# A change to a kernel

A Trainium2 kernel in Tile for eight cores. Each change is traced through the code before it is run; then its result is given, and at the end why.

## The inputs

From the reference program:

~~~python
kernel_name = 'mk_adj_preln_d2_adj_r2_bc7299'
~~~

The reference program's inputs, by name, type and shape, before any split over the cores:

~~~text
x: bfloat16 [128, 128, 256]
adj: bfloat16 [128, 128]
L0_gnn_b: bfloat16 [128]
L1_gnn_w_qkv: bfloat16 [256, 768]
L1_gnn_w_proj: bfloat16 [256, 256]
L1_gnn_b_proj: bfloat16 [256]
L1_gnn_ln_gamma: bfloat16 [256]
L1_gnn_ln_beta: bfloat16 [256]
~~~

## The kernel

This version passes the check below.

~~~python
from concourse import mybir
from concourse.libnrt import PhysicalAddress, logical_to_physical_core_id
from concourse.kernels.custom_comms.operand import get_peer_info
from concourse.masks import make_identity
ALU = mybir.AluOpType
AF = mybir.ActivationFunctionType
AX = mybir.AxisListType
ET = mybir.EngineType
BF = mybir.dt.bfloat16
F32 = mybir.dt.float32
NP = 8
EPS = 1e-5
NEG = -1e30
SAFE = 56.0
SCALE = 32 ** -0.5
def input_shard_spec():
    return {"x": (("core_a", "core_b", "hbm"), None, None)}
def kernel(tc, ins, outs):
    nc = tc.nc
    x, out = ins["x"], outs[0]
    v, s, g, t, sp = nc.vector, nc.scalar, nc.gpsimd, nc.tensor, nc.sync
    from contextlib import ExitStack
    with ExitStack() as es:
        cp = es.enter_context(tc.sbuf_pool(name="const", bufs=1))
        ap = es.enter_context(tc.sbuf_pool(name="acts", bufs=1))
        wp = es.enter_context(tc.sbuf_pool(name="work", bufs=4))
        ps = es.enter_context(tc.psum_pool(name="ps", bufs=8))
        X = [ap.tile([128, 2, 256], BF, name=f"X{k}") for k in range(NP)]
        res = [ap.tile([128, 2, 256], BF, name=f"res{k}") for k in range(NP)]
        gat = [ap.tile([128, 8, 2, 256], BF, name=f"gat{k}") for k in range(NP)]
        def load_x(k, eng):
            eng.dma_start(out=X[k][:], in_=x[2 * k:2 * k + 2].rearrange("b n f -> n b f"))
        adj = cp.tile([128, 128], BF, name="adj")
        wq = cp.tile([128, 2, 768], BF, name="wq")
        wpj = cp.tile([128, 2, 256], BF, name="wpj")
        bpj = cp.tile([128, 256], BF, name="bpj")
        gam = cp.tile([128, 256], BF, name="gam")
        bet = cp.tile([128, 256], BF, name="bet")
        b0 = cp.tile([128, 1], BF, name="b0")
        load_x(0, sp)
        s.dma_start(out=adj[:], in_=ins["adj"][:, :])
        s.dma_start(out=wq[:], in_=ins["L1_gnn_w_qkv"].rearrange("(k p) c -> p k c", p=128))
        load_x(1, sp)
        sp.dma_start(out=b0[:], in_=ins["L0_gnn_b"][:].unsqueeze(1))
        s.dma_start(out=wpj[:], in_=ins["L1_gnn_w_proj"].rearrange("(k p) c -> p k c", p=128))
        for tl, nm in ((bpj, "L1_gnn_b_proj"), (gam, "L1_gnn_ln_gamma"), (bet, "L1_gnn_ln_beta")):
            sp.dma_start(out=tl[:], in_=ins[nm][:].unsqueeze(0).broadcast_to((128, 256)))
        for k in range(2, NP):
            load_x(k, sp)
        s.preload_act_table_set("natural_log_exp_and_others")
        ident = cp.tile([128, 128], BF, name="ident")
        make_identity(nc, ident[:])
        epst = cp.tile([128, 1], F32, name="epst")
        g.memset(epst[:], EPS)
        adjT = cp.tile([128, 128], BF, name="adjT")
        pt = ps.tile([128, 128], BF, name="pt", tag="ps")
        t.transpose(pt[:], adj[:], ident[:])
        v.tensor_copy(adjT[:], pt[:])
        maskT = cp.tile([128, 128], BF, name="maskT")
        v.tensor_scalar(out=maskT[:], in0=adjT[:], scalar1=0.0, scalar2=None, op0=ALU.not_equal)
        b0f = cp.tile([128, 1], F32, name="b0f")
        v.tensor_copy(b0f[:], b0[:])
        W2 = cp.tile([128, 2, 512], BF, name="W2")
        wsum = cp.tile([128, 3], F32, name="wsum")
        v.tensor_reduce(out=wsum[:, 0:2], in_=wpj[:], op=ALU.add, axis=AX.X)
        v.tensor_reduce(out=wsum[:, 2:3], in_=bpj[:], op=ALU.add, axis=AX.X)
        v.tensor_scalar(out=wsum[:], in0=wsum[:], scalar1=1.0 / 256, scalar2=None, op0=ALU.mult)
        for k in range(2):
            v.tensor_scalar(out=W2[:, k, 0:256], in0=wpj[:, k], scalar1=wsum[:, k:k + 1], scalar2=None, op0=ALU.subtract)
            v.tensor_copy(W2[:, k, 256:512], wpj[:, k])
        crow = cp.tile([128, 512], BF, name="crow")
        v.tensor_scalar(out=crow[:, 0:256], in0=bpj[:], scalar1=wsum[:, 2:3], scalar2=None, op0=ALU.subtract)
        v.tensor_tensor(out=crow[:, 256:512], in0=bpj[:], in1=bet[:], op=ALU.add)
        V = [cp.tile([128, 2, 8, 33], BF, name=f"V{i}") for i in range(4)]
        for i in range(4):
            g.memset(V[i][:, :, :, 32:33], 1.0)
        flag = safety_flag(nc, cp, ps, wq)
        nmask = cp.tile([128, 128], F32, name="nmask")
        v.tensor_scalar(out=nmask[:], in0=adj[:], scalar1=0.0, scalar2=NEG, op0=ALU.is_equal, op1=ALU.mult)
        C = dict(nmask=nmask, wq=wq, adjT=adjT, maskT=maskT, ident=ident, b0f=b0f, W2=W2, crow=crow, gam=gam, epst=epst)
        with tc.collective(replica_groups=[list(range(8))], shared_outs=[q[:] for q in gat], sems=NP) as cc:
            D = [dict(X=X[k], res=res[k], V=V[k % 4]) for k in range(NP)]
            A = (nc, wp, ps, C)
            def at(f, k):
                if 0 <= k < NP:
                    f(*A, D[k])
            at(f_stats, 0)
            at(f_y, 0)
            at(f_stats, 1)
            with tc.manual_schedule(engines={ET.PE, ET.DVE, ET.Activation, ET.Pool}):
                for i in range(-2, NP + 2):
                    at(b_stt, i - 2)
                    at(m_scores, i)
                    at(f_qk, i + 1)
                    at(b_pv, i - 1)
                    at(f_va, i + 1)
                    at(b_ot, i - 1)
                    at(f_hT, i + 2)
                    at(b_proj, i - 1)
                    at(f_amax, i + 1)
                    at(f_y, i + 3)
                    at(f_stats, i + 4)
                    if i - 2 >= 0:
                        exchange(nc, tc, cc, i - 2, res[i - 2], gat[i - 2], gat, out)
        unsafe = nc.values_load(flag[0:1, 0:1], min_val=0, max_val=1)
        with tc.If(unsafe != 0):
            for k in range(NP):
                for f in (f_stats, f_y, f_hT, f_qk, f_va, f_amax, m_scores_max, b_pv, b_ot, b_proj, b_stt):
                    f(*A, D[k])
            with tc.collective(replica_groups=[list(range(8))], shared_outs=[q[:] for q in gat], sems=NP) as cc:
                for k in range(NP):
                    exchange(nc, tc, cc, k, res[k], gat[k], gat, out)
def safety_flag(nc, cp, ps, wq):
    v, g, t = nc.vector, nc.gpsimd, nc.tensor
    blk = cp.tile([128, 4, 32], BF, name="blk")
    g.memset(blk[:], 1.0)
    g.affine_select(out=blk[:], in_=blk[:], pattern=[[-32, 4], [0, 32]], base=0, channel_multiplier=1, compare_op=ALU.is_ge, fill=0.0)
    g.affine_select(out=blk[:], in_=blk[:], pattern=[[32, 4], [0, 32]], base=31, channel_multiplier=-1, compare_op=ALU.is_ge, fill=0.0)
    pg = ps.tile([128, 4, 128], F32, name="pg", tag="ps")
    for i in range(4):
        for k in range(2):
            t.matmul(pg[:, i], lhsT=wq[:, k, i * 128:(i + 1) * 128], rhs=wq[:, k, i * 128:(i + 1) * 128], start=(k == 0), stop=(k == 1))
    G = cp.tile([128, 4, 128], BF, name="G")
    v.tensor_tensor(out=G[:], in0=pg[:], in1=blk[:].rearrange("p a b -> p (a b)").unsqueeze(1).broadcast_to((128, 4, 128)), op=ALU.mult)
    pp = ps.tile([128, 2, 128], F32, name="pp", tag="ps")
    for i in range(2):
        t.matmul(pp[:, i], lhsT=G[:, 2 + i], rhs=G[:, i], start=True, stop=True)
    sq = cp.tile([128, 2, 128], F32, name="sq")
    rows = cp.tile([128, 2], F32, name="rows")
    for i in range(2):
        nc.scalar.activation(sq[:, i], pp[:, i], AF.Square, accum_out=rows[:, i:i + 1])
    rowb = cp.tile([128, 2], BF, name="rowb")
    v.tensor_copy(rowb[:], rows[:])
    ph = ps.tile([1, 2, 4], F32, name="ph", tag="ps")
    for i in range(2):
        t.matmul(ph[:, i], lhsT=rowb[:, i:i + 1], rhs=blk[:, :, 0], start=True, stop=True)
    okf = cp.tile([1, 8], F32, name="okf")
    v.tensor_scalar(out=okf[:], in0=ph[:].rearrange("p a b -> p (a b)"), scalar1=(SAFE / (256 * SCALE)) ** 4, scalar2=None, op0=ALU.is_le)
    okm = cp.tile([1, 1], F32, name="okm")
    v.tensor_reduce(out=okm[:], in_=okf[:], op=ALU.min, axis=AX.X)
    flag = cp.tile([1, 1], mybir.dt.int32, name="flag")
    v.tensor_scalar(out=flag[:], in0=okm[:], scalar1=-1.0, scalar2=1.0, op0=ALU.mult, op1=ALU.add)
    return flag
def m_scores_max(nc, wp, ps, C, d):
    s, v, t = nc.scalar, nc.vector, nc.tensor
    QK = d["QK"]
    P = d["P"] = [wp.tile([128, 4, 128], BF, name=f"P{i}") for i in range(4)]
    for j in range(4):
        S = ps.tile([128, 4, 128], F32, name="S", tag="ps")
        for b in range(2):
            for m in range(2):
                t.matmul(S[:, b * 2 + m], lhsT=QK[32 * j:32 * j + 32, 0, m, b * 128:(b + 1) * 128],
                         rhs=QK[32 * j:32 * j + 32, 1, m, b * 128:(b + 1) * 128], start=True, stop=True)
        Sm = wp.tile([128, 4, 128], F32, name="Sm")
        v.tensor_tensor(out=Sm[:], in0=S[:], in1=C["nmask"][:].unsqueeze(1).broadcast_to((128, 4, 128)), op=ALU.add)
        mx = wp.tile([128, 4], F32, name="mx")
        v.tensor_reduce(out=mx[:], in_=Sm[:], op=ALU.max, axis=AX.X)
        v.tensor_tensor(out=Sm[:], in0=Sm[:], in1=mx[:].unsqueeze(2).broadcast_to((128, 4, 128)), op=ALU.subtract)
        E = wp.tile([128, 4, 128], BF, name="E")
        s.activation(E[:], Sm[:], AF.Exp, scale=SCALE)
        pe = ps.tile([128, 4, 128], BF, name="pe", tag="ps")
        for i in range(4):
            t.transpose(pe[:, i], E[:, i], C["ident"][:])
        v.tensor_copy(P[j][:], pe[:])
def f_stats(nc, wp, ps, C, d):
    v, s = nc.vector, nc.scalar
    X = d["X"]
    st = wp.tile([128, 2, 6], F32, name="st")
    mv = d["mv"] = wp.tile([128, 2, 2], F32, name="mv")
    for b in range(2):
        v.bn_stats(out=st[:, b], in_=X[:, b])
    for b in range(2):
        v.bn_aggr(out=mv[:, b], in_=st[:, b])
    rs1 = d["rs1"] = wp.tile([128, 2], F32, name="rs1")
    s.activation(rs1[:], mv[:, :, 1], AF.Ln, bias=C["epst"][:])
    s.activation(rs1[:], rs1[:], AF.Exp, scale=-0.5)
def f_y(nc, wp, ps, C, d):
    v = nc.vector
    X, mv, rs1 = d["X"], d["mv"], d["rs1"]
    h = d["h"] = wp.tile([128, 2, 256], BF, name="h")
    for b in range(2):
        v.tensor_scalar(out=h[:, b], in0=X[:, b], scalar1=mv[:, b, 0:1], scalar2=rs1[:, b:b + 1], op0=ALU.subtract, op1=ALU.mult)
    v.tensor_scalar(out=h[:], in0=h[:], scalar1=0.0, scalar2=None, op0=ALU.max)
def f_hT(nc, wp, ps, C, d):
    s, t = nc.scalar, nc.tensor
    pT = ps.tile([128, 2, 2, 128], BF, name="pT", tag="ps")
    for k in range(2):
        for b in range(2):
            t.transpose(pT[:, k, b], d["h"][:, b, k * 128:(k + 1) * 128], C["ident"][:])
    hT = d["hT"] = wp.tile([128, 2, 256], BF, name="hT")
    s.copy(hT[:], pT[:].rearrange("p k b n -> p k (b n)"))
def f_qk(nc, wp, ps, C, d):
    s, t = nc.scalar, nc.tensor
    wq, hT = C["wq"], d["hT"]
    QK = d["QK"] = wp.tile([128, 2, 2, 256], BF, name="QK")
    for w in range(2):
        pq = ps.tile([128, 2, 256], F32, name="pq", tag="ps")
        for m in range(2):
            c = w * 256 + m * 128
            for k in range(2):
                t.matmul(pq[:, m], lhsT=wq[:, k, c:c + 128], rhs=hT[:, k], start=(k == 0), stop=(k == 1))
        s.copy(QK[:, w], pq[:])
def f_va(nc, wp, ps, C, d):
    s, t = nc.scalar, nc.tensor
    wq, hT, V, h = C["wq"], d["hT"], d["V"], d["h"]
    pv = ps.tile([128, 2, 256], F32, name="pv", tag="ps")
    for b in range(2):
        for k in range(2):
            t.matmul(pv[:, b], lhsT=hT[:, k, b * 128:(b + 1) * 128], rhs=wq[:, k, 512:768], start=(k == 0), stop=(k == 1))
    s.copy(V[:, :, :, 0:32], pv[:].rearrange("p b (h d) -> p b h d", d=32))
    pa = d["pa"] = ps.tile([128, 2, 256], F32, name="pa", tag="ps")
    t.matmul(pa[:].rearrange("p b f -> p (b f)"), lhsT=C["adjT"][:], rhs=h[:].rearrange("p b f -> p (b f)"), start=True, stop=True)
def f_amax(nc, wp, ps, C, d):
    v = nc.vector
    r = d["r"] = wp.tile([128, 2], F32, name="r")
    v.tensor_reduce(out=r[:], in_=d["pa"][:], op=ALU.max, axis=AX.X)
    v.tensor_scalar(out=r[:], in0=r[:], scalar1=C["b0f"][:], scalar2=0.0, op0=ALU.add, op1=ALU.max)
def m_scores(nc, wp, ps, C, d):
    s, g, t = nc.scalar, nc.gpsimd, nc.tensor
    QK = d["QK"]
    ST = [ps.tile([128, 4, 128], F32, name=f"ST{i}", tag="ps") for i in range(4)]
    for b in range(2):
        for m in range(2):
            for j in range(4):
                t.matmul(ST[j][:, b * 2 + m], lhsT=QK[32 * j:32 * j + 32, 1, m, b * 128:(b + 1) * 128],
                         rhs=QK[32 * j:32 * j + 32, 0, m, b * 128:(b + 1) * 128], start=True, stop=True)
    P = d["P"] = [wp.tile([128, 4, 128], BF, name=f"P{i}") for i in range(4)]
    for i in range(4):
        s.activation(P[i][:], ST[i][:], AF.Exp, scale=SCALE)
        g.tensor_tensor(out=P[i][:], in0=P[i][:], in1=C["maskT"][:].unsqueeze(1).broadcast_to((128, 4, 128)), op=ALU.mult)
def b_pv(nc, wp, ps, C, d):
    v, t = nc.vector, nc.tensor
    P, V = d["P"], d["V"]
    On = d["On"] = wp.tile([128, 2, 256], BF, name="On")
    for b in range(2):
        po = ps.tile([128, 8, 33], F32, name="po", tag="ps")
        for j in range(4):
            for m in range(2):
                hh = m * 4 + j
                t.matmul(po[:, hh], lhsT=P[j][:, b * 2 + m], rhs=V[:, b, hh], start=True, stop=True)
        rc = wp.tile([128, 8], F32, name="rc")
        v.reciprocal(rc[:], po[:, :, 32])
        v.tensor_tensor(out=On[:, b].rearrange("p (h d) -> p h d", d=32), in0=po[:, :, 0:32], in1=rc[:].unsqueeze(2).broadcast_to((128, 8, 32)), op=ALU.mult)
def b_ot(nc, wp, ps, C, d):
    v, t = nc.vector, nc.tensor
    On = d["On"]
    pOT = ps.tile([128, 2, 2, 128], BF, name="pOT", tag="ps")
    for b in range(2):
        for k in range(2):
            t.transpose(pOT[:, k, b], On[:, b, k * 128:(k + 1) * 128], C["ident"][:])
    OT = d["OT"] = wp.tile([128, 2, 256], BF, name="OT")
    v.tensor_copy(OT[:], pOT[:].rearrange("p k b n -> p k (b n)"))
def b_proj(nc, wp, ps, C, d):
    s, t = nc.scalar, nc.tensor
    OT, X = d["OT"], d["X"]
    ident = C["ident"]
    ss = wp.tile([128, 2], F32, name="ss")
    pj = d["pj"] = []
    for b in range(2):
        p = ps.tile([128, 512], F32, name="pj", tag="ps")
        pj.append(p)
        t.matmul(p[:], lhsT=ident[:], rhs=C["crow"][:], start=True, stop=False)
        t.matmul(p[:, 256:512], lhsT=ident[:], rhs=X[:, b], start=False, stop=False)
    for b in range(2):
        p = pj[b]
        for k in range(2):
            t.matmul(p[:], lhsT=OT[:, k, b * 128:(b + 1) * 128], rhs=C["W2"][:, k], start=False, stop=(k == 1))
        junk = wp.tile([128, 256], BF, name="junk")
        s.activation(junk[:], p[:, 0:256], AF.Square, accum_out=ss[:, b:b + 1])
    rs2 = d["rs2"] = wp.tile([128, 2], F32, name="rs2")
    s.activation(rs2[:], ss[:], AF.Ln, scale=1.0 / 256, bias=C["epst"][:])
    s.activation(rs2[:], rs2[:], AF.Exp, scale=-0.5)
def b_stt(nc, wp, ps, C, d):
    v = nc.vector
    pj, rs2, r, res = d["pj"], d["rs2"], d["r"], d["res"]
    u = wp.tile([128, 2, 256], BF, name="u")
    for b in range(2):
        v.scalar_tensor_tensor(out=u[:, b], in0=pj[b][:, 0:256], scalar=rs2[:, b:b + 1], in1=C["gam"][:], op0=ALU.mult, op1=ALU.mult)
    for b in range(2):
        v.scalar_tensor_tensor(out=res[:, b], in0=pj[b][:, 256:512], scalar=r[:, b:b + 1], in1=u[:, b], op0=ALU.add, op1=ALU.add)
def exchange(nc, tc, cc, k, res, gk, gat, out):
    for arm in tc.SwitchCoreId([ET.Pool, ET.SP], n=128):
        rank = arm.logical % 8
        node = arm.node_id_4
        dst = PhysicalAddress.from_phys(logical_to_physical_core_id(arm.logical - rank, node), node_id=node)
        if rank != 0:
            cc.remote_dma(gk[:, rank], res[:], remote_sem=cc.sems[k], pid=dst.pnc, routing_id=dst.rid,
                          dma_engine_mask=get_peer_info(arm.pa, dst).peer_dma_mask)
        else:
            if k == 0:
                cc.wait_entry_barrier(synchronizes=[gk[:]])
            tot = 0
            for q in range(1, 8):
                src = PhysicalAddress.from_phys(logical_to_physical_core_id(arm.logical + q, node), node_id=node)
                tot += get_peer_info(src, dst).peer_dma_mask.bit_count()
            nc.sync.dma_start(out=out[2 * k:2 * k + 2].rearrange("b n f -> n b f"), in_=res[:])
            cc.wait_inc(cc.sems[k], tot, acquire=[gk[:]])
            for q in range(1, 8):
                o = q * 16 + 2 * k
                nc.sync.dma_start(out=out[o:o + 2].rearrange("b n f -> n b f"), in_=gk[:, q])
~~~

## The check

Each version is built for the chip and then run in the instruction-level simulator with its race detector on. The run must end, and the outputs must be finite and agree with the reference within bounds. A version can fail by a data race, a semaphore race, a deadlock, NaN or inf, wrong values, a read of memory that it has not written, or a refusal by the build. The simulator fills memory that was never written with NaN and refuses most reads of bytes that still belong to an earlier tile. Tile gives a tile its slot at its first write; tiles of one tag take their slots in the order in which the code first writes them, while other ready work may be reordered; a deadlock over slots is found when the kernel is built.

## Change 1, to the kernel above

~~~diff
--- before.py
+++ after.py
@@ -28,6 +28,7 @@
         X = [ap.tile([128, 2, 256], BF, name=f"X{k}") for k in range(NP)]
         res = [ap.tile([128, 2, 256], BF, name=f"res{k}") for k in range(NP)]
         gat = [ap.tile([128, 8, 2, 256], BF, name=f"gat{k}") for k in range(NP)]
+        gatS = ap.tile([128, 8, 16, 256], BF, name="gatS")
         def load_x(k, eng):
             eng.dma_start(out=X[k][:], in_=x[2 * k:2 * k + 2].rearrange("b n f -> n b f"))
         adj = cp.tile([128, 128], BF, name="adj")
@@ -78,7 +79,7 @@
         nmask = cp.tile([128, 128], F32, name="nmask")
         v.tensor_scalar(out=nmask[:], in0=adj[:], scalar1=0.0, scalar2=NEG, op0=ALU.is_equal, op1=ALU.mult)
         C = dict(nmask=nmask, wq=wq, adjT=adjT, maskT=maskT, ident=ident, b0f=b0f, W2=W2, crow=crow, gam=gam, epst=epst)
-        with tc.collective(replica_groups=[list(range(8))], shared_outs=[q[:] for q in gat], sems=NP) as cc:
+        with tc.collective(replica_groups=[list(range(8))], shared_outs=[q[:] for q in gat] + [gatS[:]], sems=NP + 1) as cc:
             D = [dict(X=X[k], res=res[k], V=V[k % 4]) for k in range(NP)]
             A = (nc, wp, ps, C)
             def at(f, k):
@@ -101,15 +102,14 @@
                     at(f_y, i + 3)
                     at(f_stats, i + 4)
                     if i - 2 >= 0:
-                        exchange(nc, tc, cc, i - 2, res[i - 2], gat[i - 2], gat, out)
-        unsafe = nc.values_load(flag[0:1, 0:1], min_val=0, max_val=1)
-        with tc.If(unsafe != 0):
-            for k in range(NP):
-                for f in (f_stats, f_y, f_hT, f_qk, f_va, f_amax, m_scores_max, b_pv, b_ot, b_proj, b_stt):
-                    f(*A, D[k])
-            with tc.collective(replica_groups=[list(range(8))], shared_outs=[q[:] for q in gat], sems=NP) as cc:
+                        exchange(nc, tc, cc, i - 2, [res[i - 2]], gat[i - 2], out, 2 * i - 4)
+            unsafe = nc.values_load(flag[0:1, 0:1], min_val=0, max_val=1)
+            with tc.If(unsafe != 0):
                 for k in range(NP):
-                    exchange(nc, tc, cc, k, res[k], gat[k], gat, out)
+                    d = dict(X=X[k], res=res[k], V=V[k % 4])
+                    for f in (f_stats, f_y, f_hT, f_qk, f_va, f_amax, m_scores_max, b_pv, b_ot, b_proj, b_stt):
+                        f(*A, d)
+                exchange(nc, tc, cc, NP, res, gatS, out, 0)
 def safety_flag(nc, cp, ps, wq):
     v, g, t = nc.vector, nc.gpsimd, nc.tensor
     blk = cp.tile([128, 4, 32], BF, name="blk")
@@ -151,12 +151,12 @@
             for m in range(2):
                 t.matmul(S[:, b * 2 + m], lhsT=QK[32 * j:32 * j + 32, 0, m, b * 128:(b + 1) * 128],
                          rhs=QK[32 * j:32 * j + 32, 1, m, b * 128:(b + 1) * 128], start=True, stop=True)
-        Sm = wp.tile([128, 4, 128], F32, name="Sm")
+        Sm = wp.tile([128, 4, 128], F32, name="Sm", bufs=1)
         v.tensor_tensor(out=Sm[:], in0=S[:], in1=C["nmask"][:].unsqueeze(1).broadcast_to((128, 4, 128)), op=ALU.add)
-        mx = wp.tile([128, 4], F32, name="mx")
+        mx = wp.tile([128, 4], F32, name="mx", bufs=1)
         v.tensor_reduce(out=mx[:], in_=Sm[:], op=ALU.max, axis=AX.X)
         v.tensor_tensor(out=Sm[:], in0=Sm[:], in1=mx[:].unsqueeze(2).broadcast_to((128, 4, 128)), op=ALU.subtract)
-        E = wp.tile([128, 4, 128], BF, name="E")
+        E = wp.tile([128, 4, 128], BF, name="E", bufs=1)
         s.activation(E[:], Sm[:], AF.Exp, scale=SCALE)
         pe = ps.tile([128, 4, 128], BF, name="pe", tag="ps")
         for i in range(4):
@@ -265,7 +265,7 @@
         p = pj[b]
         for k in range(2):
             t.matmul(p[:], lhsT=OT[:, k, b * 128:(b + 1) * 128], rhs=C["W2"][:, k], start=False, stop=(k == 1))
-        junk = wp.tile([128, 256], BF, name="junk")
+        junk = wp.tile([128, 256], BF, name="junk", bufs=1)
         s.activation(junk[:], p[:, 0:256], AF.Square, accum_out=ss[:, b:b + 1])
     rs2 = d["rs2"] = wp.tile([128, 2], F32, name="rs2")
     s.activation(rs2[:], ss[:], AF.Ln, scale=1.0 / 256, bias=C["epst"][:])
@@ -273,19 +273,21 @@
 def b_stt(nc, wp, ps, C, d):
     v = nc.vector
     pj, rs2, r, res = d["pj"], d["rs2"], d["r"], d["res"]
-    u = wp.tile([128, 2, 256], BF, name="u")
+    u = wp.tile([128, 2, 256], BF, name="u", bufs=2)
     for b in range(2):
         v.scalar_tensor_tensor(out=u[:, b], in0=pj[b][:, 0:256], scalar=rs2[:, b:b + 1], in1=C["gam"][:], op0=ALU.mult, op1=ALU.mult)
     for b in range(2):
         v.scalar_tensor_tensor(out=res[:, b], in0=pj[b][:, 256:512], scalar=r[:, b:b + 1], in1=u[:, b], op0=ALU.add, op1=ALU.add)
-def exchange(nc, tc, cc, k, res, gk, gat, out):
+def exchange(nc, tc, cc, k, res, gk, out, at):
+    n = 2 * len(res)
     for arm in tc.SwitchCoreId([ET.Pool, ET.SP], n=128):
         rank = arm.logical % 8
         node = arm.node_id_4
         dst = PhysicalAddress.from_phys(logical_to_physical_core_id(arm.logical - rank, node), node_id=node)
         if rank != 0:
-            cc.remote_dma(gk[:, rank], res[:], remote_sem=cc.sems[k], pid=dst.pnc, routing_id=dst.rid,
-                          dma_engine_mask=get_peer_info(arm.pa, dst).peer_dma_mask)
+            for i, q in enumerate(res):
+                cc.remote_dma(gk[:, rank, 2 * i:2 * i + 2], q[:], remote_sem=cc.sems[k], pid=dst.pnc, routing_id=dst.rid,
+                              dma_engine_mask=get_peer_info(arm.pa, dst).peer_dma_mask)
         else:
             if k == 0:
                 cc.wait_entry_barrier(synchronizes=[gk[:]])
@@ -293,8 +295,9 @@
             for q in range(1, 8):
                 src = PhysicalAddress.from_phys(logical_to_physical_core_id(arm.logical + q, node), node_id=node)
                 tot += get_peer_info(src, dst).peer_dma_mask.bit_count()
-            nc.sync.dma_start(out=out[2 * k:2 * k + 2].rearrange("b n f -> n b f"), in_=res[:])
-            cc.wait_inc(cc.sems[k], tot, acquire=[gk[:]])
+            for i, q in enumerate(res):
+                nc.sync.dma_start(out=out[at + 2 * i:at + 2 * i + 2].rearrange("b n f -> n b f"), in_=q[:])
+            cc.wait_inc(cc.sems[k], tot * len(res), acquire=[gk[:]])
             for q in range(1, 8):
-                o = q * 16 + 2 * k
-                nc.sync.dma_start(out=out[o:o + 2].rearrange("b n f -> n b f"), in_=gk[:, q])
+                o = q * 16 + at
+                nc.sync.dma_start(out=out[o:o + n].rearrange("b n f -> n b f"), in_=gk[:, q])
~~~

### Trace

1. The diff, in order:
 - `gatS` is a new `acts` tile `[128, 8, 16, 256]` in BF, 65536 bytes per partition.
 - The collective gains `gatS[:]` in `shared_outs`, and `sems` goes from 8 to 9.
 - The main `exchange` call passes a one-element list and `at = 2 * i - 4`.
 - The `values_load` and `tc.If` move inside the first collective. The second collective is gone, a fresh `d` is built per k, and one `exchange` with `k = NP` follows the loop.
 - `Sm`, `mx`, `E` and `junk` drop from 4 slots to 1, and `u` drops from 4 to 2.
 - `exchange` loops over `res`, slices `gk[:, rank, 2 * i:2 * i + 2]`, multiplies the wait by `len(res)`, and writes out `n` batches.

2. Space per partition, with each tile padded to 32 bytes. `acts`:
 - `X` 8 x 1024 = 8192.
 - `res` 8192.
 - `gat` 8 x 8192 = 65536.
 - `gatS` 65536.
 - Sum 147456.

3. `const`:
 - adj 256, wq 3072, wpj 1024, and bpj, gam and bet 1536: 5888.
 - b0 32, ident 256, epst 32, adjT 256, maskT 256, b0f 32: 6752.
 - W2 2048, wsum 32, crow 1024: 9856.
 - V 4 x 1056 = 4224: 14080.
 - blk 256, G 1024, sq 1024: 16384.
 - rows, rowb, okf, okm and flag 160: 16544.
 - nmask 512: 17056.

4. `work`, with new slot counts:
 - P0 to P3 4 x 4 x 1024 = 16384.
 - Sm 2048, mx 32, E 1024: 19488.
 - st 4 x 64, mv 128, rs1 128: 20000.
 - h 4096, hT 4096: 28192.
 - QK 4 x 2048: 36384.
 - r 128, On 4096, rc 128, OT 4096, ss 128: 44960.
 - junk 512, rs2 128, u 2048: 47648.
 
 The total is 147456 + 17056 + 47648 = 212160. The Trainium skill's SBUF page gives 224 KiB active less 16 KiB of descriptor scratch, which is 212992. The remainder is 832 bytes, so it fits, narrowly. With the old slot counts 12896 more bytes would be needed, and the total would be over.

5. Does a single `junk` slot stall the manual schedule? `s.activation(junk[:], p[:, 0:256], AF.Square, ...)` is its only accessor, on Activation. The b=1 write needs the b=0 write released, and that write stands earlier on the same queue. It depends on nothing later, so no cycle forms.

6. Does `u` with 2 slots stall? Block k uses slot k % 2. Both its writes and its reads are DVE instructions inside one `b_stt`. Block 2 takes the slot of block 0, whose two reads precede it on DVE. Closed.

7. `Sm`, `mx` and `E` with one slot are used only in `m_scores_max`. At j=1, `Sm` waits for the `Exp` that read it at j=0. That `Exp` writes `E`, which was free. At j=1 the `Exp` waits for the four transposes of j=0, which need a `pe` bank. `S` and `pe` each live within one j. Outside those, only `pa` is held from `f_va`, and `f_amax` releases it before the scores. Eight banks suffice, and no earlier instruction waits on a later one.

8. The main path by hand. At i=2, `exchange` has k=0, `res=[res[0]]`, at=0, n=2. A sender writes `gk[:, rank, 0:2]`, all of `gat[0][:, rank]`. Rank 0 writes `out[0:2]`, waits for `tot * 1` on `sems[0]`, then writes `out[q*16:q*16+2]` from `gk[:, q]`, shape `[128, 2, 256]`. At i=5, k=3 and at=6, so rank 0 writes `out[6:8]` and, for q=1, `out[22:24]`. At i=9, k=7 and at=14, and for q=7 o = 126, ending at 128. These equal the old indices `2*k` and `q*16+2*k`. The local name `at` inside `exchange` is its parameter and does not collide with the helper in `kernel`.

9. The fallback exchange: k=8, eight `res` tiles, n=16. For i=7 the slice is `gatS[:, rank, 14:16]`, shape `[128, 2, 256]`, matching `q[:]`. Each sender sends eight DMAs onto `sems[8]`, and the wait is `tot * 8`. Can increments of different DMAs meet that wait early? It asks for the sum of all of them, so only full arrival satisfies it. `sems=NP + 1` covers index 8, and no other exchange uses it. The final write is `out[q*16:q*16+16]` from `[128, 16, 256]`, and the shapes agree.

10. Is `gatS` read before it is written? Its only reads follow `wait_inc(..., acquire=[gk[:]])` in the fallback. Slots 1 to 7 are read, and each is filled by its rank with all 16 batches. Slot 0 is never read. It has its own memory, so a peer's late fallback write cannot hit a `gat` tile that rank 0 is still storing out.

11. The fallback no longer runs `cc.wait_entry_barrier`, since k is 8. Is anything unordered by that? The collective is the same one, and rank 0 has waited on its entry barrier in exchange 0, before the If. That wait names only `gat[0]`, as `gat[1]` to `gat[7]` also show, and `gatS` has no local access before it that a peer's write could race. The builder's handling of a shared output not named there is not printed.

12. Can cores take different arms? The flag comes from `wq` through `safety_flag`. The input spec shards only `x`, so all ranks compute the same value. Senders and receiver therefore agree. If the flag is 0, no increment reaches `sems[8]` and nobody waits on it.

13. In the fallback `res[k]` is rewritten by `b_stt` while the main remote DMA may still be reading it. The ordering here rests on tracked accesses to `res[k]`. Tile generates semaphores from tile access history, and `q[:]` is a tile operand of the remote DMA. The same tracking orders the repeated stores to `out`. The fresh `d` carries X, res and V, and every other key (`mv`, `rs1`, `h`, `hT`, `QK`, `pa`, `r`, `P`, `On`, `OT`, `pj`, `rs2`) is written in the listed function order before it is read.

14. Operand legality: no new compute operand appears. The new DMAs move SBUF to SBUF or to DRAM with dim 0 as the partition, and neither side is PSUM. The output side `"b n f -> n b f"` with 16 batches stays in 512-byte contiguous runs.

15. Weighing: main-path values and waits are unchanged, and the fallback counts agree. The riskiest points are the 832-byte margin, which the byte sum closes, and the peers' write into `gatS` inside a conditional, closed by `cc.wait_inc(cc.sems[k], tot * len(res), acquire=[gk[:]])` on a semaphore of its own. What remains is the builder's acceptance of a conditional send inside a collective, on which no printed line bears. The forecast is a pass.

Verdict before the run: it passes the check (chance of passing: 75 in 100).

### Result

The version passed the check.

## Why change 1 passed

A near version was refused by the build:

~~~text
ValueError: Not enough space for pool "work" with 59.125 kb per partition, max_allocated=0 in MemoryType.SB. There was 48.1875 kb per partition left
Pool allocated at kernel.py:32
~~~

From that version to this one (the hunks that bear on the fault; 4 others are left out):

~~~diff
--- before.py
+++ after.py
@@ -29,6 +29,5 @@
         res = [ap.tile([128, 2, 256], BF, name=f"res{k}") for k in range(NP)]
         gat = [ap.tile([128, 8, 2, 256], BF, name=f"gat{k}") for k in range(NP)]
-        res2 = ap.tile([128, 16, 256], BF, name="res2")
-        gat2 = ap.tile([128, 8, 16, 256], BF, name="gat2")
+        gatS = ap.tile([128, 8, 16, 256], BF, name="gatS")
         def load_x(k, eng):
             eng.dma_start(out=X[k][:], in_=x[2 * k:2 * k + 2].rearrange("b n f -> n b f"))
@@ -153,10 +152,10 @@
                 t.matmul(S[:, b * 2 + m], lhsT=QK[32 * j:32 * j + 32, 0, m, b * 128:(b + 1) * 128],
                          rhs=QK[32 * j:32 * j + 32, 1, m, b * 128:(b + 1) * 128], start=True, stop=True)
-        Sm = wp.tile([128, 4, 128], F32, name="Sm")
+        Sm = wp.tile([128, 4, 128], F32, name="Sm", bufs=1)
         v.tensor_tensor(out=Sm[:], in0=S[:], in1=C["nmask"][:].unsqueeze(1).broadcast_to((128, 4, 128)), op=ALU.add)
-        mx = wp.tile([128, 4], F32, name="mx")
+        mx = wp.tile([128, 4], F32, name="mx", bufs=1)
         v.tensor_reduce(out=mx[:], in_=Sm[:], op=ALU.max, axis=AX.X)
         v.tensor_tensor(out=Sm[:], in0=Sm[:], in1=mx[:].unsqueeze(2).broadcast_to((128, 4, 128)), op=ALU.subtract)
-        E = wp.tile([128, 4, 128], BF, name="E")
+        E = wp.tile([128, 4, 128], BF, name="E", bufs=1)
         s.activation(E[:], Sm[:], AF.Exp, scale=SCALE)
         pe = ps.tile([128, 4, 128], BF, name="pe", tag="ps")
@@ -267,5 +266,5 @@
         for k in range(2):
             t.matmul(p[:], lhsT=OT[:, k, b * 128:(b + 1) * 128], rhs=C["W2"][:, k], start=False, stop=(k == 1))
-        junk = wp.tile([128, 256], BF, name="junk")
+        junk = wp.tile([128, 256], BF, name="junk", bufs=1)
         s.activation(junk[:], p[:, 0:256], AF.Square, accum_out=ss[:, b:b + 1])
     rs2 = d["rs2"] = wp.tile([128, 2], F32, name="rs2")
@@ -275,10 +274,11 @@
     v = nc.vector
     pj, rs2, r, res = d["pj"], d["rs2"], d["r"], d["res"]
-    u = wp.tile([128, 2, 256], BF, name="u")
+    u = wp.tile([128, 2, 256], BF, name="u", bufs=2)
     for b in range(2):
         v.scalar_tensor_tensor(out=u[:, b], in0=pj[b][:, 0:256], scalar=rs2[:, b:b + 1], in1=C["gam"][:], op0=ALU.mult, op1=ALU.mult)
     for b in range(2):
         v.scalar_tensor_tensor(out=res[:, b], in0=pj[b][:, 256:512], scalar=r[:, b:b + 1], in1=u[:, b], op0=ALU.add, op1=ALU.add)
-def exchange(nc, tc, cc, k, res, gk, gat, out, at, n):
+def exchange(nc, tc, cc, k, res, gk, out, at):
+    n = 2 * len(res)
     for arm in tc.SwitchCoreId([ET.Pool, ET.SP], n=128):
         rank = arm.logical % 8
~~~

The likeliest break was SBUF space: `gatS` adds 65536 bytes per partition beside the 65536 of `gat`. The near version kept four slots for each `work` tag, which add up to 60544 bytes, exactly the message's 59.125 kb; it had 48.1875 kb (49344 bytes) left. It also held `res2`, 8192 bytes.

In this version `bufs=1` on `Sm`, `mx`, `E` and `junk` and `bufs=2` on `u` save 6144 + 96 + 3072 + 1536 + 2048 = 12896 bytes, so the pool needs 47648. Without `res2` 57536 bytes are left, a margin of 9888. The slot cuts alone would fit, with 1696 to spare; dropping `res2` alone would stay 3008 short. Neither halfway version was run. The deciding rule, that the pool must fit what remains, comes from the message. Its figure leaves 9056 bytes more than the SBUF page's 208 KiB would.

The cuts create no slot cycle, because each reused tile's earlier readers depend on nothing later.

The fallback keeps its counts apart: `sems=NP + 1` gives it a slot of its own, and `tot * len(res)` covers eight sends per peer. `wait_inc` itself holds nothing; `acquire=[gk[:]]` makes the later reads of `gatS` wait.

On a chip. No chip run of this version is shown, and a pass in the simulator leaves that open.

The trace in hindsight. Step 4 decided it, together with the slot checks in steps 5 to 7. Its pool total of 47648 and saving of 12896 recount exactly. Its false words are "The remainder is 832 bytes, so it fits, narrowly": the near build's figure gives 57536 − 47648 = 9888 bytes. Its statement that the old slot counts would be over stands, since 60544 exceeds 57536. Step 15 repeats the false figure as "the 832-byte margin". Step 11, on a shared output that the barrier does not name, and step 15, on a conditional send, rested on builder behaviour that is not printed. The pass settles that the build accepts both as written; whether the run entered the `tc.If` arm, and so exercised the conditional sends, is not shown. Step 12's "nobody waits on it" is too strong: every announced count is waited for at the end of the kernel, and where the arm is not taken the join pads the count, so that wait is met without any send.

To carry over. When a change adds a large SBUF tile and lowers `bufs` to pay for it, sum each pool in padded bytes against the space left, and check for each lowered tag that the earlier tile's readers depend on nothing later.
